# A change to a kernel

A Trainium2 kernel in raw Bass. Each change is traced through the code before it is run; then its result is given, and at the end why.

## The kernel

This version passes the check below. Parts that the changes do not touch are left out, as marked.

~~~python
from contextlib import ExitStack
import concourse.bass as bass
from concourse import mybir
F32 = mybir.dt.float32
F32R = mybir.dt.float32r
ALU = mybir.AluOpType
ACT = mybir.ActivationFunctionType
AX_X = mybir.AxisListType.X
P = 128
BANK = 512
FIRST = 4
EPS = 1e-5
class SbufMap:
    def __init__(self, nc, offset):
        self.nc, self.at = nc, offset
    def tensor(self, name, shape, dtype=F32):
        size = 4
        for n in shape[1:]:
            size *= n
        got = self.nc.alloc_sbuf_tensor_at(name, shape, dtype, offset=self.at)
        self.at += (size + 31) // 32 * 32
        assert self.at <= self.nc.sbuf_usable_end, name
        return got
def as_f32(tile):
    return tile.bitcast(F32)
def interleave(big, small, lead, rate):
# ... lines 27 to 29 left out
    while big or small:
        order += small[:rate]
        del small[:rate]
# ... lines 33 to 59 stand in the diff
    for b in range(4):
        under = SbufMap(nc, place.at)
# ... lines 62 to 64 left out
    q_hi, q_lo, k_hi, k_lo = ([place.tensor(f"{name}0", [P, L], F32R)] for name in ("q_hi", "q_lo", "k_hi", "k_lo"))
    for name, tiles in (("q_hi", q_hi), ("q_lo", q_lo), ("k_hi", k_hi), ("k_lo", k_lo)):
# ... lines 67 to 70 left out
    q32 = place.tensor("q32", [P, L])
    v_raw = place.tensor("v_raw", [P, JB, P])
    assert place.at == shared["nt_at"] + 8 * L * 4
# ... lines 74 to 83 stand in the diff
    first_rstd = [place.tensor(f"first_rstd{k}", [P, 1]) for k in range(FIRST)]
    first_neg_mean = [place.tensor(f"first_neg_mean{k}", [P, 1]) for k in range(FIRST)]
    first_shift = [place.tensor(f"first_shift{k}", [P, 1]) for k in range(FIRST)]
    gamma_col = place.tensor("gamma_col", [P, 1])
    stats = [place.tensor(f"stats{b}", [P, 12]) for b in range(2)]
    mean_var = [place.tensor(f"mean_var{b}", [P, 2]) for b in range(2)]
# ... lines 90 to 99 left out
    scores, attended = shared["scores"], shared["attended"]
# ... lines 101 to 107 stand in the diff
    s_negmean = sem("s_negmean")
    s_q32, s_qhi, s_qlo = sem("s_q32"), sem("s_qhi"), sem("s_qlo")
# ... lines 110 to 112 left out
    s_pthi, s_ptlo = sem("s_pthi"), sem("s_ptlo")
# ... lines 114 to 122 stand in the diff
    s_f_n = [sem(f"s_f_n{k}") for k in range(FIRST)]
    s_turn, s_hi, s_lo = shared["s_turn"], shared["s_hi"], shared["s_lo"]
    first_n = shared["first_n"]
# ... lines 126 to 128 left out
    def quarter_in(h, n, j, parity, lag):
        back = (j - lag) // JB
        at = (j - lag) % JB
        if isinstance(h, int) and h + back < 0 or isinstance(h, int) and h + back >= heads:
            return None
# ... lines 134 to 142 stand in the diff
        slot(heads - 1, (heads - 1) * JB, 1, False, True)
        return heads, heads * JB
    def sync(sp):
        def rows_of(h):
            return bass.ts(h, P)
        def load_x(h):
            sp.dma_start(x_raw[:], x[rows_of(h), :]).then_inc(s_x_in, 16)
        def load_k(h):
            sp.dma_start(k_raw[:], ctx[rows_of(h), :]).then_inc(s_k_in, 16)
# ... lines 152 to 154 left out
        def load_v_native(h, parity):
# ... lines 156 to 163 stand in the diff
            for pair in range(2):
# ... lines 165 to 168 left out
        def send_gain(h, half):
            sp.wait_ge(s_gain, h * 2 + half + 1)
            sp.dma_start(scratch[bass.ds(h * 2 + half, 1), :].rearrange("a (p j) -> (a p) j", p=P),
# ... lines 172 to 186 stand in the diff
            known = isinstance(h, int)
            if not first:
                gather(h - 1, n - JB, 1, 1 - parity)
# ... lines 190 to 205 stand in the diff
        load_v(0)
        for tile, dram in shared["loads"]:
            sp.dma_start(tile, dram).then_inc(s_pre, 16)
# ... lines 209 to 212 left out
        load_v_native(0, 0)
# ... lines 214 to 239 stand in the diff
            nc.gpsimd.tensor_tensor(q_scale[b][:], var_scaled[b][:], minus_half[:], ALU.pow).then_inc(s_qscale, 1)
            pool.wait_ge(s_negmean, h + 1)
            pool.wait_ge(s_qscale, h + 1)
            nc.gpsimd.tensor_tensor(q_shift[b][:], neg_mean[b][:], q_scale[b][:], ALU.mult).then_inc(s_qshift, 1)
        def low_keys(h, b):
            pool.wait_ge(s_khi, h + 1)
            nc.gpsimd.tensor_tensor(k_lo[b][:], k_raw[:], as_f32(k_hi[b][:]), ALU.subtract).then_inc(s_klo, 1)
# ... lines 247 to 255 stand in the diff
            count, half, q, _, parity = quarter
            keys = slice(*QUARTER_KEYS[q])
            pool.wait_ge(s_pthi, count + 1)
            nc.gpsimd.tensor_tensor(pt_lo[2 * parity + half][:, :, keys, :], pt[2 * parity + half][:, :, keys, :],
# ... lines 260 to 270 stand in the diff
            pool.wait_ge(s_f_rstd, k + 1)
# ... lines 272 to 290 stand in the diff
                    first_factor(0)
        nc.gpsimd.memset(minus_half[:], -0.5).then_inc(s_const, 1)
        nc.gpsimd.memset(shared["zero_col"][:], 0.0).then_inc(s_const, 1)
        nc.gpsimd.memset(ident[:], 0.0).then_inc(s_const, 1)
        pool.wait_ge(s_const, 3)
        nc.gpsimd.affine_select(out=ident[:], in_=ident[:], compare_op=ALU.not_equal, fill=1.0, base=0,
                                pattern=[[-1, P]], channel_multiplier=1).then_inc(s_const, 1)
# ... lines 298 to 300 left out
        for j in range(JB):
# ... lines 302 to 319 stand in the diff
        def high_probs(quarter):
            if quarter is None:
                return
            count, half, q, head, parity = quarter
# ... lines 324 to 329 left out
        def load_x(h):
            act.dma_start(x_raw[:], x[rows_of(h), :]).then_inc(s_x_in, 16)
        def load_k(h):
            act.dma_start(k_raw[:], ctx[rows_of(h), :]).then_inc(s_k_in, 16)
        def load_v(h):
            act.dma_start(v_raw[:, 0:SPLIT, :], ctx_t[rows_of(h), 0:SPLIT * P].rearrange("p (b d) -> p b d", d=P)
                         ).then_inc(s_v_in, 16)
# ... lines 337 to 345 stand in the diff
                act.wait_ge(s_blocks, s - 1)
            nc.scalar.activation(probs[j % 2][:], scores[j % 2][:], ACT.Exp, bias=neg_max[:, j:j + 1],
                                 accum_out=row_sum[b][:, j:j + 1]).then_inc(s_exp, 1)
        def queries(h, b):
            act.wait_ge(s_qshift, h + 1)
            if not (isinstance(h, int) and h == 0):
                act.wait_ge(s_qlo, h)
# ... lines 353 to 383 left out
        def slot(h, n, parity, first, last):
            known = isinstance(h, int)
            more = not (known and h + 2 >= heads)
            for j in range(JB):
# ... lines 388 to 403 left out
                if j == 5 and more:
                    act.wait_ge(s_q32, h + 2)
                    load_x(h + 2)
                if j == 5 and not first:
# ... lines 408 to 421 stand in the diff
                if last and j == 7:
# ... lines 423 to 427 left out
        def first_high(u):
            act.wait_ge(s_turn, u + 1)
            nc.scalar.activation(shared["nt_hi"][first_place(u)], first_turned[u % 2], ACT.Copy).then_inc(s_hi, 1)
        for j in range(4):
            high_probs(quarter_in(h, n, j, 0, HIGH_LAG))
            if j == 1:
                normalise_first(1)
# ... lines 435 to 446 stand in the diff
            if not (isinstance(s, int) and s < 2):
                pe.wait_ge(s_exp, s - 1)
            queries = slice(j * P, (j + 1) * P)
            for i, (q, k) in enumerate(((q_hi, k_hi), (q_hi, k_lo), (q_lo, k_hi))):
                if j == 0 and i == 0:
                    pe.wait_ge(s_qhi, h + 1)
# ... lines 453 to 457 left out
                for c in range(2):
                    last = mm(scores[j % 2][:, c * BANK:(c + 1) * BANK], q[b][:, queries],
                              k[b][:, c * BANK:(c + 1) * BANK], start=(i == 0), stop=(i == 2))
            last.then_inc(s_scores, 1)
        def attended_products(quarter):
# ... lines 463 to 465 left out
            at = 2 * b + half
            pe.wait_ge(s_ptlo, count + 1)
            if q == 0:
                if half == 0:
# ... lines 470 to 476 stand in the diff
                    v = v_lo if i == 2 else v_hi
                    moved = pt_lo[at][:, :, key, :] if i == 1 else hi[half][q][:, :, key - first_key, :]
# ... lines 479 to 496 left out
        pe.wait_ge(s_const, 4)
        h, n = over_heads(pe, slot)
        for j in range(JB):
            attended_products(quarter_in(h, n, j, 0, LAG))
# ... lines 501 to 515 stand in the diff
            nc.vector.tensor_reduce(neg_max[:, j:j + 1], scores[j % 2][:], AX_X, ALU.max,
# ... lines 517 to 523 left out
        def statistics(h, b, c):
            if c == 0:
                dve.wait_ge(s_x_in, h * 16 + 16)
            nc.vector.bn_stats(stats[b][:, 6 * c:6 * c + 6],
                               x_raw[:, c * BANK:(c + 1) * BANK]).then_inc(s_stat, 1)
        def variance(h, b):
            nc.vector.bn_aggr(mean_var[b][:], stats[b][:]).then_inc(s_stats, 1)
            dve.wait_ge(s_stats, h + 1)
            nc.vector.tensor_scalar(neg_mean[b][:], mean_var[b][:, 0:1], -1.0, None, ALU.mult).then_inc(s_negmean, 1)
            nc.vector.tensor_scalar(var_scaled[b][:], mean_var[b][:, 1:2], EPS, float(P),
                                    ALU.add, ALU.mult).then_inc(s_var, 1)
        def inverse_sums(h, half, b):
# ... lines 536 to 541 stand in the diff
                nc.vector.bn_stats(stats[k % 2][:, 6 * c:6 * c + 6],
                                   first_n[k][:, c * BANK:(c + 1) * BANK]).then_inc(s_f_stat, 1)
            dve.wait_ge(s_f_stat, 2 * k + 2)
            nc.vector.bn_aggr(first_mean_var[k][:], stats[k % 2][:]).then_inc(s_f_stats, 1)
            dve.wait_ge(s_f_stats, k + 1)
            nc.vector.tensor_scalar(first_neg_mean[k][:], first_mean_var[k][:, 0:1], -1.0, None,
                                    ALU.mult).then_inc(s_f_var, 1)
            nc.vector.tensor_scalar(first_var_eps[k][:], first_mean_var[k][:, 1:2], EPS, None,
                                    ALU.add).then_inc(s_f_var, 1)
        def low_first(u):
            dve.wait_ge(s_hi, u + 1)
            at = first_place(u)
# ... lines 554 to 560 stand in the diff
                    dve.wait_ge(s_stat, h * 2 + 4)
                if j == 0 and not first:
# ... lines 563 to 570 stand in the diff
                    inverse_sums(h, 0, parity)
                if j in (0, 1) and not last:
# ... lines 573 to 603 stand in the diff
    groups = tiles // GT
    KB = D // P
    E = shared["w2_raw"].shape[2]
# ... lines 607 to 612 left out
    w2_both = shared["w2_both"]
    w2_raw, b1_col, b2_row = shared["w2_raw"], shared["b1_col"], shared["b2_row"]
    place = SbufMap(nc, shared["end"])
    home = shared["first_n"]
# ... lines 617 to 622 left out
    low, after = SbufMap(nc, place.at), SbufMap(nc, place.at)
    hidden = [place.tensor(f"hidden{b}", [P, BANK]) for b in range(2)]
# ... lines 625 to 632 stand in the diff
    ident, minus_half = shared["ident"], shared["minus_half"]
    stats = place.tensor("stats2", [P, 12])
    mean_var = [place.tensor(f"mean_var2{k}", [P, 2]) for k in range(GT)]
    var_eps = [place.tensor(f"var_eps{k}", [P, 1]) for k in range(GT)]
    rstd = [place.tensor(f"rstd{k}", [P, 1]) for k in range(GT)]
    logit_part = place.tensor("logit_part", [P, GT, E])
    logits = place.tensor("logits", [P, GT, E])
# ... lines 640 to 645 left out
    assert place.at <= shared["top_at"]
    work, lt_ps, l_ps, y_ps = (shared[name] for name in ("work", "lt_ps", "l_ps", "y_ps"))
# ... lines 648 to 654 stand in the diff
    s_squares, s_nhi, s_nlo = sem("s_squares"), sem("s_nhi"), sem("s_nlo")
# ... lines 656 to 665 left out
    s_y, s_yadd = [sem(f"s_y{b}") for b in range(2)], sem("s_yadd")
# ... lines 667 to 674 left out
    def gathered(k):
# ... lines 676 to 684 stand in the diff
    v_ready = len(chunks)
    chunks += [(u_raw[:, k, :], u_hi[:, k, :], u_lo[:, k, :]) for k in range(RB)]
    def chunks_at(e):
        return range(2 * e + 1, min(2 * e + 3, len(chunks)))
    def weights_loaded(eng, n):
        if n == 0:
            eng.wait_ge(shared["s_w1_low"], 16 * len(shared["w1_low_loads"]))
        if n in shared["w1_high_firsts"]:
            eng.wait_ge(shared["s_w1_high"][shared["w1_high_firsts"].index(n)], 16)
        if n == KB:
            eng.wait_ge(shared["s_v_all"], 16 * len(shared["v_loads"]))
        if n == v_ready:
# ... lines 697 to 703 stand in the diff
                sp.wait_ge(s_out[b], g * 32 + (i // 4) * 16)
            sp.dma_start(result[b][:], x1[bass.ts(g * GT + i // 2, P), i % 2 * BANK:(i % 2 + 1) * BANK]
                         ).then_inc(s_res[b], 16)
# ... lines 707 to 718 left out
        def spread_alpha(g, r):
# ... lines 720 to 723 left out
            for e in range(2):
                sp.dma_start(alpha_wide[r % 2][64 * e:64 * e + 64, :],
                             alphas[bass.ds(g * E + (2 * r + e), 1), :].rearrange("a n -> (a n)")
# ... lines 727 to 746 stand in the diff
            for r in range(RB):
                spread_alpha(g, r)
            store(g, 0)
            for i in range(1, 5):
                if not last and i < 3:
                    gather(g, i + 1)
                store(g, i)
# ... lines 754 to 760 stand in the diff
            sp.wait_ge(s_out[b], groups * 32)
    def gpsimd(pool):
# ... lines 763 to 788 stand in the diff
                                 bias=b1_col[:, e:e + 1]).then_inc(s_relu, 1)
            act.wait_ge(s_relu, g * KB + (e + 1))
            nc.scalar.activation(ht_hi[e % 2][:], hidden[e % 2][:], ACT.Copy).then_inc(s_hhi, 1)
        def high_gated(g, r):
            act.wait_ge(s_gated, g * RB + (r + 1))
            nc.scalar.activation(gt_hi[:, r, :], gated[:, r, :], ACT.Copy).then_inc(s_ghi, 1)
        def high_n(g, k):
            if k == 0:
                act.wait_ge(s_v, g * RB + RB)
            act.wait_ge(s_n_in[k], g * GATHERS + GATHERS)
            nc.scalar.activation(tokens_of(nt_hi, k), gathered(k), ACT.Copy).then_inc(s_nhi, 1)
        def slot(g, first, last):
# ... lines 801 to 807 stand in the diff
            act.wait_ge(s_centred, g + 1)
            nc.scalar.activation(e_logits[:], centred[:], ACT.Exp).then_inc(s_exp, 1)
            act.wait_ge(s_at_turn, g + 1)
            nc.scalar.activation(alpha_t[:], lt_ps[0:GT * E, 0:P], ACT.Copy).then_inc(s_at, 1)
            for r in range(RB):
                high_gated(g, r)
# ... lines 814 to 823 stand in the diff
        def hidden_products(g, e):
            def product(k, i):
                if k == 0 and i == 0:
                    if e == 0 and isinstance(g, int) and g == 0:
                        pe.wait_ge(s_lo, LEAD)
# ... lines 829 to 919 left out
    def low_weights(n, dve):
        raw, hi, lo = chunks[n]
        dve.wait_ge(s_whi, n + 1)
        nc.vector.tensor_tensor(lo, raw, as_f32(hi), ALU.subtract).then_inc(s_wlo, 1)
    def vector_first(dve):
        dve.wait_ge(s_w2, 1)
        nc.vector.tensor_tensor(w2_both[:, :, E:2 * E], w2_raw[:], as_f32(w2_both[:, :, 0:E]),
                                ALU.subtract).then_inc(s_w2, 1)
# ... lines 928 to 935 stand in the diff
        def variance(g, k):
            nc.vector.bn_aggr(mean_var[k][:], stats[:]).then_inc(s_stats, 1)
# ... lines 938 to 943 stand in the diff
        def turn_squares(g, k, first):
# ... lines 945 to 980 left out
        def add_residual(g, i):
            dve.wait_ge(s_y[i % 2], g * GT + (i // 2 + 1))
            dve.wait_ge(s_res[i % 4], g * 32 + (i // 4 * 16 + 16))
            nc.vector.tensor_tensor(result[i % 4][:], y_ps[i % 2], result[i % 4][:],
                                    ALU.add).then_inc(s_yadd, 1)
        def slot(g, first, last):
            for e in range(KB):
# ... lines 988 to 990 left out
                if e in STATISTICS_AT and not last:
                    k = STATISTICS_AT.index(e)
                    statistics(g, k)
                    dve.wait_ge(s_stat, g * (2 * GT) + (2 * k + 2))
                if e in NORMALISED_AT and not last:
                    normalise(g, NORMALISED_AT.index(e))
                if e in SQUARES_AT and not last:
                    turn_squares(g, SQUARES_AT.index(e), first)
                low_hidden(g, e)
# ... lines 1000 to 1005 stand in the diff
# ... lines 1006 to 1009 left out
            for i in range(2 * GT):
                add_residual(g, i)
# ... lines 1012 to 1022 stand in the diff
    place = SbufMap(nc, (nc.sbuf_base + 31) // 32 * 32)
    shared = {
        "w2_raw": place.tensor("w2_raw", [P, KB, E]),
        "w2_both": place.tensor("w2_both", [P, KB, 2 * E], F32R),
        "b1_col": place.tensor("b1_col", [P, KB]),
        "b2_row": place.tensor("b2_row", [P, E]),
        "ident": place.tensor("ident", [P, P]),
# ... lines 1030 to 1045 left out
    shared["first_n"] = [place.tensor(f"first_n{k}", [P, D]) for k in range(FIRST)]
# ... lines 1047 to 1063 left out
    with ExitStack() as stack:
        def sem(name):
# ... lines 1066 to 1074 stand in the diff
        attended = shared["attended"] = [psum(f"attended{b}", [P, BANK]) for b in range(2)]
        halves = [slice(c * BANK, (c + 1) * BANK) for c in range(2)]
        shared["turned"] = [tile[:] for tile in spare]
        shared["spare"] = [tile[:].rearrange("p k n -> p (k n)") for tile in spare]
        shared["work"] = [scores[1][:, half] for half in halves]
# ... lines 1080 to 1110 stand in the diff
    from concourse.bass_utils import run_bass_kernel_spmd
    x = np.asarray(inputs["x"])
    ctx = np.asarray(inputs["ctx_2048"])
    B, S, D = x.shape
    heads = B * S // P
    U, V = np.asarray(inputs["L0_ffn_U"]), np.asarray(inputs["L0_ffn_V"])
    experts, _, rank = U.shape
    ctx_t = ctx.reshape(heads, P, 2, 2, D // P, P // 4).transpose(0, 5, 3, 2, 4, 1)
# ... lines 1119 to 1134 left out
    args = [nc.dram_tensor(name, a.shape, mybir.dt.from_np(a.dtype), kind="ExternalInput").ap()
            for name, a in arrays.items()]
    args.append(nc.dram_tensor("out", (B * S, D), F32, kind="ExternalOutput").ap())
# ... lines 1138 to 1140 left out
~~~

## The check

Each version is built for the chip and then run in the instruction-level simulator with its race detector on. The run must end, and the outputs must be finite and agree with the reference within bounds. A version can fail by a data race, a semaphore race, a deadlock, NaN or inf, wrong values, a read of memory that it has not written, or a refusal by the build. The simulator fills memory that was never written with NaN and refuses most reads of bytes that still belong to an earlier tile.

## Change 1, to the kernel above

~~~diff
--- before.py
+++ after.py
@@ -33,27 +33,26 @@
         order += big[:1]
         del big[:1]
     return order
-def attention(nc, sem, x, ctx, ctx_t, gamma, x1, scratch, shared):
+def attention(nc, sem, x, ctx, ctx_t, gamma, att, x1, scratch, shared):
     rows, L = x.shape
     heads = rows // P
     JB = L // P
     HALF = JB // 2
-    SPLIT = 5
+    SPLIT = 6
     NAT = JB - SPLIT
     QB = 4
     SB = P // QB
     LAG = 12
     LOW_LAG = 10
     HIGH_LAG = 9
-    QUARTER_KEYS = ((0, 1), (1, 2), (2, 3), (3, 5))
+    QUARTER_KEYS = ((0, 1), (1, 2), (2, 4), (4, 6))
     assert L == 2 * BANK and HALF * P == BANK
     place = SbufMap(nc, shared["loaded_at"])
     pb = [place.tensor(f"pb{b}", [P, QB * JB, HALF, SB]) for b in range(2)]
     hi = [[place.tensor(f"pt_hi{b}_{q}", [P, QB, hi_k - lo_k, P], F32R) for q, (lo_k, hi_k) in
            enumerate(QUARTER_KEYS)] for b in range(1)]
     top = SbufMap(nc, shared["top_at"])
-    x1_out = [top.tensor(f"x1_out{b}", [P, BANK]) for b in range(2)]
-    hi.append([(top if q < 2 else place).tensor(f"pt_hi1_{q}", [P, QB, hi_k - lo_k, P], F32R)
+    hi.append([(top if q < 3 else place).tensor(f"pt_hi1_{q}", [P, QB, hi_k - lo_k, P], F32R)
                for q, (lo_k, hi_k) in enumerate(QUARTER_KEYS)])
     assert place.at == shared["loaded_end"]
     pt, pt_lo = [], []
@@ -74,10 +73,10 @@
     v_hi = [place.tensor(f"v_hi{b}", [P, SPLIT, P], F32R) for b in range(2)]
     v_lo = [place.tensor(f"v_lo{b}", [P, SPLIT, P], F32R) for b in range(2)]
     v_nat = [place.tensor(f"v_nat{b}", [P, NAT, P]) for b in range(2)]
-    x_res = place.tensor("x_res", [P, L])
+    x_half = place.tensor("x_half", [P, BANK])
     probs = [place.tensor(f"probs{b}", [P, L]) for b in range(2)]
-    gain_row = [place.tensor(f"gain_row{b}", [P, BANK]) for b in range(2)]
-    scaled = [place.tensor(f"scaled{b}", [P, BANK]) for b in range(2)]
+    gain_row = place.tensor("gain_row", [P, BANK])
+    att_out = [place.tensor(f"att_out{b}", [P, BANK]) for b in range(2)]
     first_in_order = [place.tensor("first_in_order0", [P, L])] + shared["first_n"][:FIRST - 1]
     first_mean_var = [place.tensor(f"first_mean_var{k}", [P, 2]) for k in range(FIRST)]
     first_var_eps = [place.tensor(f"first_var_eps{k}", [P, 1]) for k in range(FIRST)]
@@ -101,7 +100,7 @@
     first_turned = shared["turned"]
     s_gamma = sem("s_gamma")
     s_x_in, s_k_in, s_v_in, s_vn_in = sem("s_x_in"), sem("s_k_in"), sem("s_v_in"), sem("s_vn_in")
-    s_res_in = [sem(f"s_res_in{b}") for b in range(2)]
+    s_res_in = sem("s_res_in")
     s_pre = shared["s_pre"]
     s_stat, s_stats, s_var, s_qscale, s_qshift = (sem("s_stat"), sem("s_stats"), sem("s_var"), sem("s_qscale"),
                                                   sem("s_qshift"))
@@ -114,9 +113,9 @@
     s_pv = shared["s_pv"]
     s_inv, s_gain = sem("s_inv"), sem("s_gain")
     s_gain_out = [sem(f"s_gain_out{b}") for b in range(2)]
-    s_gain_in = [sem(f"s_gain_in{b}") for b in range(2)]
-    s_scaled, s_added = sem("s_scaled"), shared["s_added"]
-    s_x1, s_const = shared["s_x1"], shared["s_const"]
+    s_gain_in, s_scaled, s_added = sem("s_gain_in"), sem("s_scaled"), sem("s_added")
+    s_att_out = shared["s_att_out"]
+    s_att, s_const = shared["s_att"], shared["s_const"]
     s_f_in = [sem(f"s_f_in{k}") for k in range(FIRST)]
     s_f_stat, s_f_stats, s_f_var, s_f_rstd = sem("s_f_stat"), sem("s_f_stats"), sem("s_f_var"), sem("s_f_rstd")
     s_f_shift = sem("s_f_shift")
@@ -134,9 +133,9 @@
         return n + (j - lag), at // 4, at % 4, h + back, (parity + back) % 2
     def over_heads(eng, slot):
         slot(0, 0, 0, True, False)
-        for h in range(1, 4):
+        for h in range(1, FIRST + 2):
             slot(h, h * JB, h % 2, False, False)
-        with eng.Fori(2, heads // 2 - 1) as pair:
+        with eng.Fori(FIRST // 2 + 1, heads // 2 - 1) as pair:
             slot(pair * 2, pair * (2 * JB), 0, False, False)
             slot(pair * 2 + 1, pair * (2 * JB) + JB, 1, False, False)
         slot(heads - 2, (heads - 2) * JB, 0, False, False)
@@ -156,8 +155,8 @@
             sp.dma_start(v_nat[parity][:], ctx_t[rows_of(h), SPLIT * P:].rearrange("p (b d) -> p b d", d=P)
                          ).then_inc(s_vn_in, 16)
         def load_residual(h, b):
-            half = slice(b * BANK, (b + 1) * BANK)
-            sp.dma_start(x_res[:, half], x[rows_of(h), half]).then_inc(s_res_in[b], 16)
+            sp.wait_ge(s_added, h * 2 + b)
+            sp.dma_start(x_half[:], x[rows_of(h), b * BANK:(b + 1) * BANK]).then_inc(s_res_in, 16)
         def gather(h, n, half, parity):
             sp.wait_ge(s_blocks, n + 4 * half + 4)
             dst = pt[2 * parity + half]
@@ -172,15 +171,21 @@
                           gain[half][:]).then_inc(s_gain_out[half], 16)
         def spread_gain(h, half):
             sp.wait_ge(s_gain_out[half], h * 16 + 16)
-            sp.dma_start(gain_row[half][:], scratch[bass.ds(h * 2 + half, 1), :].rearrange("a n -> (a n)")
-                          .partition_broadcast(P)).then_inc(s_gain_in[half], 16)
-        def store_x1(h, b):
-            sp.wait_ge(s_added, h * 2 + b + 1)
-            sp.dma_start(x1[rows_of(h), b * BANK:(b + 1) * BANK], x1_out[b][:]).then_inc(s_x1[b], 16)
+            sp.wait_ge(s_scaled, h * 2 + half)
+            sp.dma_start(gain_row[:], scratch[bass.ds(h * 2 + half, 1), :].rearrange("a n -> (a n)")
+                         .partition_broadcast(P)).then_inc(s_gain_in, 16)
+        def store_attended(h, b):
+            if isinstance(h, int) and h < FIRST:
+                sp.wait_ge(s_added, h * 2 + b + 1)
+                dst = x1
+            else:
+                sp.wait_ge(s_att_out, h * 2 + b + 1)
+                dst = att
+            sp.dma_start(dst[rows_of(h), b * BANK:(b + 1) * BANK], att_out[b][:]).then_inc(s_att[b], 16)
         def load_first(n):
             sp.wait_ge(s_scores, n)
             for b in range(2):
-                sp.wait_ge(s_x1[b], 16 * len(first_n))
+                sp.wait_ge(s_att[b], 16 * len(first_n))
             for k, tile in enumerate(first_n):
                 sp.dma_start(tile[:], x1[bass.ts(k, P), :]).then_inc(s_f_in[k], 16)
         def slot(h, n, parity, first, last):
@@ -190,16 +195,19 @@
             if last:
                 load_first(n)
             if not (known and h < 3):
-                store_x1(h - 3, 1)
+                store_attended(h - 3, 1)
+            if known and 2 <= h < FIRST + 2:
+                spread_gain(h - 2, 1)
+                load_residual(h - 2, 1)
             if not first:
                 send_gain(h - 1, 1)
-                spread_gain(h - 1, 0)
             gather(h, n, 0, parity)
             if not (known and h < 2):
-                store_x1(h - 2, 0)
+                store_attended(h - 2, 0)
             send_gain(h, 0)
-            if not first:
-                spread_gain(h - 1, 1)
+            if known and 1 <= h < FIRST + 1:
+                spread_gain(h - 1, 0)
+                load_residual(h - 1, 0)
         load_x(0)
         load_k(0)
         sp.dma_start(gamma_col[:], gamma.rearrange("a b -> (a b)").partition_broadcast(P)).then_inc(s_gamma, 16)
@@ -214,26 +222,20 @@
         h, n = over_heads(sp, slot)
         gather(h - 1, n - JB, 1, 1)
         send_gain(h - 1, 1)
-        spread_gain(h - 1, 0)
-        store_x1(h - 3, 1)
-        load_residual(h - 2, 1)
+        store_attended(h - 3, 1)
         sp.wait_ge(s_gather[0], heads * GATHERS)
         for tile, dram in shared["w1_low_loads"]:
             sp.dma_start(tile, dram).then_inc(shared["s_w1_low"], 16)
-        store_x1(h - 2, 0)
-        load_residual(h - 1, 0)
-        sp.wait_ge(s_scaled, h * 2 - 2)
-        spread_gain(h - 1, 1)
+        store_attended(h - 2, 0)
         sp.wait_ge(s_gather[1], heads * GATHERS)
         for k, (tile, dram) in enumerate(shared["w1_high_loads"]):
             sp.dma_start(tile, dram).then_inc(shared["s_w1_high"][k], 16)
-        store_x1(h - 2, 1)
-        load_residual(h - 1, 1)
-        store_x1(h - 1, 0)
+        store_attended(h - 2, 1)
+        store_attended(h - 1, 0)
         sp.wait_ge(s_pv, n)
         for tile, dram in shared["v_loads"]:
             sp.dma_start(tile, dram).then_inc(shared["s_v_all"], 16)
-        store_x1(h - 1, 1)
+        store_attended(h - 1, 1)
     def gpsimd(pool):
         def scale_of_queries(h, b):
             pool.wait_ge(s_var, h + 1)
@@ -247,9 +249,6 @@
         def low_values(h, b):
             pool.wait_ge(s_vhi, h + 1)
             nc.gpsimd.tensor_tensor(v_lo[b][:], v_raw[:, 0:SPLIT, :], as_f32(v_hi[b][:]), ALU.subtract).then_inc(s_vlo, 1)
-        def low_queries(h, b):
-            pool.wait_ge(s_qhi, h + 1)
-            nc.gpsimd.tensor_tensor(q_lo[b][:], q32[:], as_f32(q_hi[b][:]), ALU.subtract).then_inc(s_qlo, 1)
         def low_probs(quarter):
             if quarter is None:
                 return
@@ -260,11 +259,8 @@
                                     as_f32(hi[half][q][:]), ALU.subtract).then_inc(s_ptlo, 1)
         def add_residual(h, b):
             pool.wait_ge(s_scaled, h * 2 + b + 1)
-            pool.wait_ge(s_res_in[b], h * 16 + 16)
-            if not (isinstance(h, int) and h == 0):
-                pool.wait_ge(s_x1[b], h * 16)
-            nc.gpsimd.tensor_tensor(x1_out[b][:], x_res[:, b * BANK:(b + 1) * BANK], scaled[b][:],
-                                    ALU.add).then_inc(s_added, 1)
+            pool.wait_ge(s_res_in, (h * 2 + b) * 16 + 16)
+            nc.gpsimd.tensor_tensor(att_out[b][:], att_out[b][:], x_half[:], ALU.add).then_inc(s_added, 1)
         def first_factor(k):
             pool.wait_ge(s_f_var, 2 * k + 2)
             nc.gpsimd.tensor_tensor(first_rstd[k][:], first_var_eps[k][:], minus_half[:], ALU.pow).then_inc(s_f_rstd, 1)
@@ -272,19 +268,15 @@
             nc.gpsimd.tensor_tensor(first_shift[k][:], first_neg_mean[k][:], first_rstd[k][:],
                                     ALU.mult).then_inc(s_f_shift, 1)
         def slot(h, n, parity, first, last):
-            early = isinstance(h, int) and h < 2
+            own = isinstance(h, int) and 2 <= h < FIRST + 2
             for j in range(JB):
-                if j == 6 and not last:
-                    low_queries(h + 1, 1 - parity)
                 low_probs(quarter_in(h, n, j, parity, LOW_LAG))
-                if j == 0 and not (isinstance(h, int) and h < 3):
-                    add_residual(h - 3, 1)
                 if j == 2 and not last:
                     low_keys(h + 1, 1 - parity)
                 if j == 3 and not last:
                     scale_of_queries(h + 1, 1 - parity)
-                if j == 4 and not early:
-                    add_residual(h - 2, 0)
+                if j in (3, 7) and own:
+                    add_residual(h - 2, j // 4)
                 if j == 7:
                     low_values(h, parity)
                 if last and j == 6:
@@ -302,18 +294,17 @@
             if j == 0:
                 first_factor(1)
             low_probs(quarter_in(h, n, j, 0, LOW_LAG))
-            if j == 0:
-                add_residual(h - 3, 1)
-            if j == 1:
-                add_residual(h - 2, 0)
             if j in (1, 2):
                 first_factor(j + 1)
-            if j == 5:
-                add_residual(h - 2, 1)
         for j in range(2):
             low_probs(quarter_in(h + 1, n + JB, j, 1, LOW_LAG))
-        add_residual(h - 1, 0)
-        add_residual(h - 1, 1)
+    def take_attended(h, n, half, act):
+        act.wait_ge(s_pv, n + 4 * half + 4)
+        if not (isinstance(h, int) and h == 0):
+            act.wait_ge(s_att[half], h * 16)
+        nc.scalar.activation(att_out[half][:].rearrange("p (j a c) -> p a j c", j=HALF, c=SB),
+                             attended[half][:].rearrange("p (a j c) -> p a j c", j=HALF, c=SB),
+                             ACT.Copy).then_inc(s_att_out, 1)
     def scalar(act):
         def rows_of(h):
             return bass.ts(h, P)
@@ -337,9 +328,6 @@
         def load_v_native(h, parity):
             act.dma_start(v_nat[parity][:], ctx_t[rows_of(h), SPLIT * P:].rearrange("p (b d) -> p b d", d=P)
                          ).then_inc(s_vn_in, 16)
-        def load_residual(h, b):
-            half = slice(b * BANK, (b + 1) * BANK)
-            act.dma_start(x_res[:, half], x[rows_of(h), half]).then_inc(s_res_in[b], 16)
         def exps(s, j, b):
             act.wait_ge(s_max, s + 1)
             if not (isinstance(s, int) and s < 2):
@@ -408,14 +396,8 @@
                     if not (known and h < 2):
                         act.wait_ge(s_pv, n - JB)
                     load_v_native(h, parity)
-                if j == 6 and not first:
-                    if not (known and h < 2):
-                        act.wait_ge(s_added, h * 2 - 3)
-                    load_residual(h - 1, 0)
-                if j == 2 and not (known and h < 2):
-                    if not (known and h < 3):
-                        act.wait_ge(s_added, h * 2 - 4)
-                    load_residual(h - 2, 1)
+                if j in (1, 5) and not (known and h < 2):
+                    take_attended(h - 2, n - 2 * JB, j // 4, act)
                 if j == 4 and not last:
                     queries(h + 1, 1 - parity)
                     high_queries(h + 1, n + JB, 1 - parity)
@@ -435,12 +417,18 @@
             first_high(j)
             if j == 0:
                 gains(h - 1, 1)
+                take_attended(h - 2, n - 2 * JB, 0, act)
         normalise_first(2)
         normalise_first(3)
         for j in range(4, JB):
             high_probs(quarter_in(h, n, j, 0, HIGH_LAG))
             first_high(j)
+            if j == 5:
+                take_attended(h - 2, n - 2 * JB, 1, act)
         high_probs(quarter_in(h + 1, n + JB, 0, 1, HIGH_LAG))
+        take_attended(h - 1, n - JB, 0, act)
+    def scalar_end(act):
+        take_attended(heads - 1, (heads - 1) * JB, 1, act)
     def tensor(pe):
         mm = nc.tensor.matmul
         def score_products(s, j, h, b):
@@ -470,7 +458,7 @@
                     pe.wait_ge(s_vlo, h + 1)
                     pe.wait_ge(s_vn_in, h * 16 + 16)
                 if not (isinstance(h, int) and h == 0):
-                    pe.wait_ge(s_scaled, h * 2 + half - 1)
+                    pe.wait_ge(s_att_out, h * 2 + half - 1)
             first_key, end_key = QUARTER_KEYS[q]
             for key in range(first_key, end_key):
                 for i in range(3):
@@ -501,15 +489,6 @@
             turn_first(j)
         for j in range(4):
             attended_products(quarter_in(h + 1, n + JB, j, 1, LAG))
-    def scale_attended(h, n, half, dve):
-        dve.wait_ge(s_pv, n + 4 * half + 4)
-        dve.wait_ge(s_gain_in[half], h * 16 + 16)
-        if not (isinstance(h, int) and h == 0):
-            dve.wait_ge(s_added, h * 2 + half - 1)
-        nc.vector.tensor_tensor(scaled[half][:].rearrange("p (j a c) -> p a j c", j=HALF, c=SB),
-                                attended[half][:].rearrange("p (a j c) -> p a j c", j=HALF, c=SB),
-                                gain_row[half][:].rearrange("p (a c j) -> p a j c", j=HALF, c=SB),
-                                ALU.mult).then_inc(s_scaled, 1)
     def vector(dve):
         def maxima(s, j):
             dve.wait_ge(s_scores, s + 1)
@@ -536,6 +515,15 @@
             if not (isinstance(h, int) and h == 0):
                 dve.wait_ge(s_gain, h * 2 + half - 1)
             nc.vector.reciprocal(inv_sum[half][:], row_sum[b][:, half * HALF:(half + 1) * HALF]).then_inc(s_inv, 1)
+        def scale_attended(h, half):
+            dve.wait_ge(s_att_out, h * 2 + half + 1)
+            dve.wait_ge(s_gain_in, (h * 2 + half) * 16 + 16)
+            own = att_out[half][:].rearrange("p (j a c) -> p a j c", j=HALF, c=SB)
+            nc.vector.tensor_tensor(own, own, gain_row[:].rearrange("p (a c j) -> p a j c", j=HALF, c=SB),
+                                    ALU.mult).then_inc(s_scaled, 1)
+        def low_queries(h, b):
+            dve.wait_ge(s_qhi, h + 1)
+            nc.vector.tensor_tensor(q_lo[b][:], q32[:], as_f32(q_hi[b][:]), ALU.subtract).then_inc(s_qlo, 1)
         def first_statistics(k):
             dve.wait_ge(s_f_in[k], 16)
             for c in range(2):
@@ -554,7 +542,7 @@
             nc.vector.tensor_tensor(shared["nt_lo"][at], first_turned[u % 2], as_f32(shared["nt_hi"][at]),
                                     ALU.subtract).then_inc(s_lo, 1)
         def slot(h, n, parity, first, last):
-            early = isinstance(h, int) and h < 2
+            own = isinstance(h, int) and 2 <= h < FIRST + 2
             for j in range(JB):
                 maxima(n + j, j)
                 if j == 3 and not last:
@@ -563,8 +551,8 @@
                     blocks(n - 1, JB - 1, h - 1)
                 elif j > 0:
                     blocks(n + j - 1, j - 1, h)
-                if j in (2, 6) and not early:
-                    scale_attended(h - 2, n - 2 * JB, j // 4, dve)
+                if j in (3, 7) and own:
+                    scale_attended(h - 2, j // 4)
                 if j == 2 and not first:
                     inverse_sums(h - 1, 1, 1 - parity)
                 if j == 6:
@@ -573,31 +561,25 @@
                     statistics(h + 1, 1 - parity, j)
                 if j == 3 and not last:
                     variance(h + 1, 1 - parity)
+                if j == 6 and not last:
+                    low_queries(h + 1, 1 - parity)
                 if last and j in (5, 7):
                     first_statistics(j // 2 - 2)
         statistics(0, 0, 0)
         statistics(0, 0, 1)
         dve.wait_ge(s_stat, 2)
         variance(0, 0)
-        dve.wait_ge(s_qhi, 1)
-        nc.vector.tensor_tensor(q_lo[0][:], q32[:], as_f32(q_hi[0][:]), ALU.subtract).then_inc(s_qlo, 1)
+        low_queries(0, 0)
         h, n = over_heads(dve, slot)
         blocks(n - 1, JB - 1, h - 1)
-        scale_attended(h - 2, n - 2 * JB, 0, dve)
         inverse_sums(h - 1, 1, 1)
         first_statistics(2)
         first_statistics(3)
         dve.wait_ge(s_vlo, h)
-        for u in range(4):
+        for u in range(2 * FIRST):
             low_first(u)
-        scale_attended(h - 2, n - 2 * JB, 1, dve)
-        for u in range(4, 2 * FIRST):
-            low_first(u)
-        scale_attended(h - 1, n - JB, 0, dve)
-    def vector_end(dve):
-        scale_attended(heads - 1, (heads - 1) * JB, 1, dve)
-    return sync, gpsimd, scalar, tensor, vector, vector_end
-def mixture(nc, sem, x1, alphas, shared, out):
+    return sync, gpsimd, scalar, tensor, vector, scalar_end
+def mixture(nc, sem, x, att, x1, scratch, alphas, shared, out):
     rows, D = x1.shape
     tiles = rows // P
     GT = BANK // P
@@ -625,8 +607,12 @@
     ht_lo = [low.tensor(f"ht_lo{b}", [P, BANK], F32R) for b in range(2)]
     logits_t = after.tensor("logits_t", [2 * E, BANK])
     assert place.at == under.at
+    lent = SbufMap(nc, place.at)
     gt_hi = place.tensor("gt_hi", [P, RB, BANK], F32R)
+    gain_wide = lent.tensor("gain_wide", [P, D])
+    x_wide = [lent.tensor(f"x_wide{b}", [P, D]) for b in range(2)]
     alpha_wide = [place.tensor(f"alpha_wide{b}", [P, BANK]) for b in range(2)]
+    assert place.at == lent.at
     alpha_t = place.tensor("alpha_t", [GT * E, P])
     top = SbufMap(nc, shared["top_at"])
     result = [top.tensor(f"result{b}", [P, BANK]) for b in range(4)]
@@ -648,7 +634,8 @@
     value_ps = shared["spare"] + work
     s_u_in = sem("s_u_in")
     s_w2, s_whi, s_wlo = sem("s_w2"), sem("s_whi"), sem("s_wlo")
-    s_xin = [sem(f"s_xin{b}") for b in range(2)]
+    s_xin, s_gain_wide, s_mult, s_sum, s_x1 = sem("s_xin2"), sem("s_gain_wide"), sem("s_mult"), sem("s_sum"), sem("s_x1")
+    s_x_wide = [sem(f"s_x_wide{b}") for b in range(2)]
     s_stat, s_stats, s_var, s_rstd, s_normed = (sem("s_stat2"), sem("s_stats2"), sem("s_var2"),
                                                 sem("s_rstd"), sem("s_normed"))
     s_turn, s_lo = shared["s_turn"], shared["s_lo"]
@@ -676,9 +663,9 @@
         return home[k][:].rearrange("p (a k c) -> p a k c", a=4, c=32)
     def tokens_of(nt, k):
         return nt[:, :, k * P:(k + 1) * P].rearrange("p k (a c) -> p a k c", c=32)
-    STATISTICS_AT = (1, 2, 5, 6)
-    NORMALISED_AT = (2, 3, 6, 7)
-    SQUARES_AT = (3, 4)
+    STATISTICS_AT = (2, 3)
+    NORMALISED_AT = (3, 4)
+    SQUARES_AT = (4, 5)
     cols = [slice(e * P, (e + 1) * P) for e in range(KB)]
     chunks = [(w1_raw[:, :, c], w1_hi[:, :, c], w1_lo[:, :, c]) for c in cols]
     chunks += [(v_raw[:, k:k + 2, :], v_hi[:, k:k + 2, :], v_lo[:, k:k + 2, :]) for k in range(0, KB, 2)]
@@ -697,7 +684,19 @@
             eng.wait_ge(s_u_in, 16)
     def sync(sp):
         def load(t, k):
-            sp.dma_start(home[k][:], x1[bass.ts(t, P), :]).then_inc(s_xin[k % 2], 16)
+            sp.dma_start(home[k][:], att[bass.ts(t, P), :]).then_inc(s_xin, 16)
+        def load_gain(t, g, k):
+            if not (isinstance(g, int) and g == 0 and k == 0):
+                sp.wait_ge(s_mult, g * GT + k)
+            sp.dma_start(gain_wide[:], scratch[bass.ts(t, 2), :].rearrange("a n -> (a n)")
+                         .partition_broadcast(P)).then_inc(s_gain_wide, 16)
+        def load_x(t, g, k):
+            if k >= 2:
+                sp.wait_ge(s_sum, g * GT + (k - 1))
+            sp.dma_start(x_wide[k % 2][:], x[bass.ts(t, P), :]).then_inc(s_x_wide[k % 2], 16)
+        def store_x1(t, g, k):
+            sp.wait_ge(s_sum, g * GT + (k + 1))
+            sp.dma_start(x1[bass.ts(t, P), :], home[k][:]).then_inc(s_x1, 16)
         def load_residual(g, i):
             b = i % 4
             if not (isinstance(g, int) and g == 0 and i < 4):
@@ -727,20 +726,34 @@
                              .partition_broadcast(64)).then_inc(s_wide[r % 2], 16)
         def slot(g, first, last):
             if not last:
+                t = g * GT + GT
+                if not first:
+                    sp.wait_ge(s_y[1], g * GT)
+                load_gain(t, g, 0)
+                for k in range(2):
+                    load_x(t + k, g, k)
                 for k in range(2):
                     if first:
                         sp.wait_ge(s_turn, LEAD)
                     else:
                         sp.wait_ge(s_n_in[k + 2], g * GATHERS)
-                    load(g * GT + (GT + k), k)
+                    load(t + k, k)
                 if first:
-                    sp.wait_ge(shared["s_pv"], tiles * KB)
                     sp.dma_start(u_raw[:], shared["u_dram"]).then_inc(s_u_in, 16)
+                load_gain(t + 1, g, 1)
+                store_x1(t, g, 0)
+                load_x(t + 2, g, 2)
+                load_gain(t + 2, g, 2)
+                store_x1(t + 1, g, 1)
+                load_x(t + 3, g, 3)
                 gather(g, 0)
                 gather(g, 1)
                 for k in range(2, GT):
                     sp.wait_ge(s_n_in[k - 2], g * GATHERS + GATHERS)
-                    load(g * GT + (GT + k), k)
+                    load(t + k, k)
+                load_gain(t + 3, g, 3)
+                store_x1(t + 2, g, 2)
+                store_x1(t + 3, g, 3)
             for i in range(4):
                 load_residual(g, i)
             store_alpha(g)
@@ -754,7 +767,7 @@
                 load_residual(g, i + 3)
             for i in range(5, 2 * GT):
                 store(g, i)
-        for s in shared["s_x1"]:
+        for s in shared["s_att"]:
             sp.wait_ge(s, 16 * tiles)
         over_groups(sp, slot)
         for b in range(4):
@@ -763,26 +776,43 @@
         def factor(g, k):
             pool.wait_ge(s_var, g * GT + (k + 1))
             nc.gpsimd.tensor_tensor(rstd[k][:], var_eps[k][:], minus_half[:], ALU.pow).then_inc(s_rstd, 1)
+        def scale_and_add(g, k):
+            pool.wait_ge(s_xin, (g * GT + k) * 16 + 16)
+            pool.wait_ge(s_gain_wide, (g * GT + k) * 16 + 16)
+            halves = home[k][:].rearrange("p (h j q) -> p h j q", h=2, q=P)
+            nc.gpsimd.tensor_tensor(halves, halves, gain_wide[:].rearrange("p (h q j) -> p h j q", h=2, q=P),
+                                    ALU.mult).then_inc(s_mult, 1)
+            pool.wait_ge(s_x_wide[k % 2], g * 32 + (k // 2 * 16 + 16))
+            pool.wait_ge(s_mult, g * GT + (k + 1))
+            nc.gpsimd.tensor_tensor(home[k][:], home[k][:], x_wide[k % 2][:], ALU.add).then_inc(s_sum, 1)
         def low_n(g, k):
             pool.wait_ge(s_nhi, g * GT + (k + 1))
             nc.gpsimd.tensor_tensor(tokens_of(nt_lo, k), gathered(k), as_f32(tokens_of(nt_hi, k)),
                                     ALU.subtract).then_inc(s_nlo, 1)
         def slot(g, first, last):
             if not last:
-                for k in range(GT):
-                    factor(g, k)
+                for pair in range(2):
+                    for k in range(2 * pair, 2 * pair + 2):
+                        scale_and_add(g, k)
+                    for k in range(2 * pair, 2 * pair + 2):
+                        factor(g, k)
                 for k in range(GT):
                     low_n(g, k)
         over_groups(pool, slot)
+    def high_weights(n, act):
+        raw, hi, lo = chunks[n]
+        weights_loaded(act, n)
+        nc.scalar.activation(hi, raw, ACT.Copy).then_inc(s_whi, 1)
+    def scalar_first(act):
+        act.wait_ge(shared["s_pre"], 16 * len(shared["loads"]))
+        nc.scalar.activation(w2_both[:, :, 0:E], w2_raw[:], ACT.Copy).then_inc(s_w2, 1)
+        act.wait_ge(shared["s_pv"], KB * (tiles - 1))
+        high_weights(0, act)
     def scalar(act):
-        def split_weights(n):
-            raw, hi, lo = chunks[n]
-            weights_loaded(act, n)
-            nc.scalar.activation(hi, raw, ACT.Copy).then_inc(s_whi, 1)
         def high_hidden(g, e):
             act.wait_ge(s_hidden, g * KB + (e + 1))
             if isinstance(g, int) and g == 0 and e == 0:
-                act.wait_ge(shared["s_added"], 2 * tiles)
+                act.wait_ge(shared["s_att_out"], 2 * tiles)
             if not (isinstance(g, int) and g == 0 and e < 2):
                 act.wait_ge(s_route, g * KB + (e - 1))
             nc.scalar.activation(hidden[e % 2][:], work[e % 2], ACT.Relu,
@@ -801,7 +831,7 @@
             for e in range(KB):
                 if first:
                     for n in chunks_at(e):
-                        split_weights(n)
+                        high_weights(n, act)
                 high_hidden(g, e)
             act.wait_ge(s_route, g * KB + KB)
             nc.scalar.activation(logits_t[:], lt_ps[0:2 * E, :], ACT.Copy).then_inc(s_lt_out, 1)
@@ -814,10 +844,6 @@
             if not last:
                 for k in range(GT):
                     high_n(g, k)
-        act.wait_ge(shared["s_pre"], 16 * len(shared["loads"]))
-        nc.scalar.activation(w2_both[:, :, 0:E], w2_raw[:], ACT.Copy).then_inc(s_w2, 1)
-        act.wait_ge(shared["s_pv"], KB * (tiles - 1))
-        split_weights(0)
         over_groups(act, slot)
     def tensor(pe):
         mm = nc.tensor.matmul
@@ -928,8 +954,7 @@
         low_weights(0, dve)
     def vector(dve):
         def statistics(g, k):
-            b = k % 2
-            dve.wait_ge(s_xin[b], g * 32 + (k // 2 * 16 + 16))
+            dve.wait_ge(s_sum, g * GT + (k + 1))
             for c in range(2):
                 nc.vector.bn_stats(stats[:, 6 * c:6 * c + 6],
                                    home[k][:, c * BANK:(c + 1) * BANK]).then_inc(s_stat, 1)
@@ -938,6 +963,7 @@
             dve.wait_ge(s_stats, g * GT + (k + 1))
             nc.vector.tensor_scalar(var_eps[k][:], mean_var[k][:, 1:2], EPS, None, ALU.add).then_inc(s_var, 1)
         def normalise(g, k):
+            dve.wait_ge(s_x1, (g * GT + k) * 16 + 16)
             dve.wait_ge(s_rstd, g * GT + (k + 1))
             nc.vector.tensor_scalar(home[k][:], home[k][:], mean_var[k][:, 0:1], rstd[k][:],
                                     ALU.subtract, ALU.mult).then_inc(s_normed, 1)
@@ -1000,6 +1026,13 @@
                 if e in STATISTICS_AT and not last:
                     variance(g, k)
             softmax(g)
+            if not last:
+                for k in (2, 3):
+                    statistics(g, k)
+                    dve.wait_ge(s_stat, g * (2 * GT) + (2 * k + 2))
+                    variance(g, k)
+                for k in (2, 3):
+                    normalise(g, k)
             gate(g, 0)
             gate(g, 1)
             low_gated(g, 0)
@@ -1012,11 +1045,12 @@
                 if i < 2 and not last:
                     turn_squares(g, i + 2, first)
         over_groups(dve, slot)
-    return sync, gpsimd, scalar, tensor, vector, vector_first
+    return sync, gpsimd, scalar, tensor, vector, scalar_first, vector_first
 def cross_attention_and_mixture(nc, x, ctx, ctx_t, gamma, u_t, v_t, w1, b1_t, w2, b2, out):
     D, KR = v_t.shape
     E = w2.shape[1]
     KB, RB = D // P, KR // P
+    att = nc.dram_tensor("attended_rows", tuple(x.shape), F32, kind="Internal").ap()
     x1 = nc.dram_tensor("x1", tuple(x.shape), F32, kind="Internal").ap()
     alphas = nc.dram_tensor("alphas", (x.shape[0] // BANK * E, BANK), F32, kind="Internal").ap()
     scratch = nc.dram_tensor("gains", (2 * x.shape[0] // P, BANK), F32, kind="Internal").ap()
@@ -1066,9 +1100,9 @@
             return stack.enter_context(nc.semaphore(name))
         def psum(name, shape):
             return stack.enter_context(nc.psum_tensor(name, shape, F32))
-        for name in ("s_pre", "s_const", "s_pv", "s_added", "s_turn", "s_hi", "s_lo", "s_w1_low", "s_v_all"):
+        for name in ("s_pre", "s_const", "s_pv", "s_att_out", "s_turn", "s_hi", "s_lo", "s_w1_low", "s_v_all"):
             shared[name] = sem(name)
-        shared["s_x1"] = [sem(f"s_x1{b}") for b in range(2)]
+        shared["s_att"] = [sem(f"s_att{b}") for b in range(2)]
         shared["s_w1_high"] = [sem(f"s_w1_high{k}") for k in range(len(shared["w1_high_loads"]))]
         scores = shared["scores"] = [psum(f"scores{b}", [P, 2 * BANK]) for b in range(2)]
         spare = [psum(f"spare{b}", [P, 4, P]) for b in range(2)]
@@ -1080,31 +1114,32 @@
         shared["lt_ps"] = scores[0][:, halves[0]]
         shared["l_ps"] = scores[0][:, halves[1]].rearrange("p (i n) -> p i n", n=P)
         shared["y_ps"] = [tile[:] for tile in attended]
-        parts = (attention(nc, sem, x, ctx, ctx_t, gamma, x1, scratch, shared), mixture(nc, sem, x1, alphas, shared, out))
+        *attention_parts, scalar_end = attention(nc, sem, x, ctx, ctx_t, gamma, att, x1, scratch, shared)
+        *mixture_parts, scalar_first, vector_first = mixture(nc, sem, x, att, x1, scratch, alphas, shared, out)
         block = stack.enter_context(nc.Block())
         @block.sync
         def _(sp):
-            for sync, *_ in parts:
-                sync(sp)
+            attention_parts[0](sp)
+            mixture_parts[0](sp)
         @block.gpsimd
         def _(pool):
-            for _, gpsimd, *_ in parts:
-                gpsimd(pool)
+            attention_parts[1](pool)
+            mixture_parts[1](pool)
         @block.scalar
         def _(act):
-            for _, _, scalar, *_ in parts:
-                scalar(act)
+            attention_parts[2](act)
+            scalar_first(act)
+            scalar_end(act)
+            mixture_parts[2](act)
         @block.tensor
         def _(pe):
-            for *_, tensor, _, _ in parts:
-                tensor(pe)
+            attention_parts[3](pe)
+            mixture_parts[3](pe)
         @block.vector
         def _(dve):
-            (*_, attention_vector, attention_end), (*_, mixture_vector, mixture_first) = parts
-            attention_vector(dve)
-            mixture_first(dve)
-            attention_end(dve)
-            mixture_vector(dve)
+            attention_parts[4](dve)
+            vector_first(dve)
+            mixture_parts[4](dve)
 def kernel(**inputs):
     import numpy as np
     import concourse.bacc as bacc
~~~

### Trace

1. Hunks in order.
- Key split: `SPLIT` 5 to 6, with `QUARTER_KEYS` changed to match; `x1_out` dropped; `hi[1]` q<3 moves to `top`.
- Buffers: `x_half`, single `gain_row` and `att_out[2]` replace `x_res`, `scaled` and the gain pair.
- Semaphores: single `s_res_in` and `s_gain_in`; new `s_att_out` and `s_att[2]`.
- `over_heads`: static heads 1..5, then `Fori(FIRST // 2 + 1, ...)`.
- sync: `load_residual`, `spread_gain`, and `store_attended`, which picks x1 or att; tail shortened.
- gpsimd: in-place `add_residual` for heads 0..3 only; `low_queries` leaves for DVE.
- scalar: `take_attended` evacuates PSUM; `scalar_end`.
- tensor: bank reuse waits on `s_att_out`.
- vector: in-place `scale_attended` for heads 0..3.
- mixture: `gain_wide` and `x_wide` lie over `gt_hi` and `alpha_wide`; new `load_gain`, `load_x`, `store_x1`, `scale_and_add`; statistics and normalise move. Block assembly follows.

2. Key split. Quarter widths are 1, 1, 2, 2, total 6 = SPLIT, and NAT = 2. `hi[1]` has q 0..2 in `top`: 1+1+2 key blocks, each QB*P*4 = 2048 B, so 8192 B. The old top use was 2 blocks (4096 B) plus `x1_out` (4096 B), also 8192 B. The `place` side is policed by `assert place.at == shared["loaded_end"]`. Old: pt_hi0 5 blocks + pt_hi1 3 blocks = 8. New: 6 + 2 = 8. This closes.

3. PSUM evacuation. `take_attended` waits `s_pv >= n + 4*half + 4`, and PE reuse waits `s_att_out >= h*2 + half - 1`. For head 1 half 0 that is 1, the evacuation of (0,0). The ScalarE output is fp32 SBUF from one PSUM input, which is legal. Closed.

4. Early heads, no-deadlock trace at slot 2. SP runs `spread_gain(0, 1)`, waiting `s_scaled >= 1`. DVE produces it at slot 2, j = 3, after ACT's evacuation at j = 1 and the gain load from slot 1. `load_residual(0, 1)` waits `s_added >= 1`, from Pool j = 3. DVE performs the scaling before `variance(h + 1)` in the same j, so Pool's `scale_of_queries` gets its `s_var` too. At the end of slot 2, `load_residual(1, 0)` waits `s_added >= 2`, from Pool j = 7. No cycle shows.

5. Which stores go where? The target is chosen by `if isinstance(h, int) and h < FIRST`. Head k half 0 is stored in slot k+2, and half 1 in slot k+3 through `store_attended(h - 3, 1)`. Head 0: slots 2 and 3. Head 2: slots 4 and 5. Head 3 half 0: slot 5, static, `s_added >= 7`, target x1. Head 3 half 1: slot 6.

6. Is slot 6 static? `for h in range(1, FIRST + 2)` gives 1..5. Then `Fori(3, heads // 2 - 1)` starts with h = pair*2 = 6, a runtime value. So `h - 3` is not an int although it equals 3. The input `ctx_2048` is reshaped to `heads` blocks of 128 rows; if 2048 is its sequence length, heads is at least 16 and pair runs 3..6 or further. The shapes themselves are not printed, so this is only likely.

7. Follow slot 6. The dynamic branch waits `s_att_out >= 3*2+1+1 = 8` and writes `att[rows_of(3), 512:1024]`. The required `s_added >= 8` is absent. `att_out[1]` at that time is modified in place by DVE (`s_scaled` 8) and then by Pool `add_residual(3, 1)` in slot 5, j = 7, which increments `s_added` to 8.

8. Does another wait order Pool's add before this DMA read? SP first does `gather(5, 40, 1, 1)`, waiting `s_blocks >= 48`. DVE's blocks(47) comes after its slot 5, j = 7 scaling, so the scaling is covered. Pool is reached only through PE: score 48, whose `maxima` DVE issues before blocks(47), may depend on attended quarter 47-12 = 35, whose `s_ptlo` Pool makes at step 45, j = 5. Pool's add comes at step 47, after that. `low_values(5)` follows the add, but PE needs `s_vlo` for head 5 only at step 52. The last `load_residual(3, 1)` waits `s_added >= 7`. Nothing printed covers the eighth add. The DMA read of `att_out[1]` and Pool's write are unordered: a data race.

9. The next writer shares the flaw. `take_attended(4, ..., 1)` waits `s_att[1] >= 64`, met by that premature store, so ScalarE's write is not ordered behind Pool's add either.

10. Consequence for x1. `load_first` reads `x1[bass.ts(3, P), :]`, waiting `s_att[b] >= 64`. The count is met, but columns 512..1023 of tile 3 were never written to x1; they went to att. Unwritten DRAM would enter `first_statistics(3)`. This is later, at the last slot.

11. Gains in DRAM. `send_gain` increments `s_gain_out[half]`. The only printed waiter is `spread_gain`, now called for heads 0..3. The tail used to wait for heads*16 through `spread_gain(h - 1, 1)`; that call is gone. Mixture's `load_gain` reads `scratch` rows of tiles 4 onwards and waits only `s_mult`. Omitted `gains` lines may wait for the previous head before reusing `gain`, but no further head follows the last one, and `s_gain_out` is local to attention. The entry wait on `s_att` counts other DMAs, not the gain DMA. The Trainium skill's DMA page states that a DMA reading what an earlier one wrote needs its completion semaphore, the same queue not sufficing. The last head's gain rows are therefore likely a second unordered pair, whatever heads is.

12. Lent space. 4096 + 2*4096 = 12288 B, held equal to `gt_hi` plus `alpha_wide` by `assert place.at == lent.at`. Refill in slot g waits `s_y[1] >= g*GT`, the last product of the prior group, PE completing matmuls in order. Alpha spreading follows `store_x1(t + 3, g, 3)`, which waits the fourth `s_sum`. Closed.

13. Mixture data flow. `scale_and_add` waits att rows, gain, x rows and its own `s_mult` before adding; all operands are SBUF, legal for GpSimd. Single `s_xin` has two loads in flight at once (k = 0 and 1), and `s_xin >= 16` can be met by mixed completions: the skill warns that a shared semaphore then does not prove the first landed. A further possible fault, later than slot 6.

14. Ranking. First met: the slot 6 store of head 3 half 1 against Pool's add, both unordered and misdirected. Later come the unwritten half of x1 tile 3, the shared `s_xin`, and perhaps the unawaited gain DMA. The forecast is a data race.

Verdict before the run: it fails with a data race (chance of passing: 6 in 100).

### Result

The version failed with a data race.

~~~text
RaceCondition: Single-core race (core 0)
READ(att_out1_112) without proper synchronization with prior op WRITE(att_out1_112) which is Pool instruction #81, but this READ is only synchronized with Pool instructions through #78. The current op is SDMA packets on HWDGE queue of SP (qSPDynamicHW) engines 0,1,2,3,4,5,6,7,8,9,10,11,12,13,14,15 (#140 on engine 0).
Prior Instruction I-1202 :  PL TensorTensor wait:S[s_res_in]>=128 out=[dt.float32@att_out1_112_set:[[512, 128], [1, 512]]] in=[dt.float32@att_out1_112_set:[[512, 128], [1, 512]], dt.float32@x_half_107_set:[[512, 128], [1, 512]]] op=AluOpType.add  update:S[s_added]++1
Current Instruction I-418 :  SP DMACopy out=[dt.float32@attended_rows_set:R[SP_tmp_416][[1024, 128], [1, 512]], R64[SP_bcreg1_lo:SP_bcreg1_hi]] in=[dt.float32@att_out1_112_set:[[512, 128], [1, 512]], R64[SP_bcreg1_lo:SP_bcreg1_hi]] queue=qSPDynamicHW mode=Copy oob_is_err=True cce_op=AluOpType.bypass single_packet=False ant_dge_precooked=True  update:S[s_att1]+=16
~~~

## Trying a fix

Steps 6 to 8 found it: the message's SP read of `att_out1_112`, incrementing `s_att1`, lacks Pool #81 (`s_res_in` 128, head 3 half 1); only #78 is covered. Static heads through 7 supply branch and destination. Step 11's gain wait is added, and step 13's counters, `s_x1` included, are mended too.

~~~diff
--- before.py
+++ after.py
@@ -134,7 +134,7 @@
     def over_heads(eng, slot):
         slot(0, 0, 0, True, False)
-        for h in range(1, FIRST + 2):
+        for h in range(1, FIRST + 4):
             slot(h, h * JB, h % 2, False, False)
-        with eng.Fori(FIRST // 2 + 1, heads // 2 - 1) as pair:
+        with eng.Fori(FIRST // 2 + 2, heads // 2 - 1) as pair:
             slot(pair * 2, pair * (2 * JB), 0, False, False)
             slot(pair * 2 + 1, pair * (2 * JB) + JB, 1, False, False)
@@ -237,4 +237,6 @@
             sp.dma_start(tile, dram).then_inc(shared["s_v_all"], 16)
         store_attended(h - 1, 1)
+        for s in s_gain_out:
+            sp.wait_ge(s, heads * 16)
     def gpsimd(pool):
         def scale_of_queries(h, b):
@@ -635,5 +637,7 @@
     s_u_in = sem("s_u_in")
     s_w2, s_whi, s_wlo = sem("s_w2"), sem("s_whi"), sem("s_wlo")
-    s_xin, s_gain_wide, s_mult, s_sum, s_x1 = sem("s_xin2"), sem("s_gain_wide"), sem("s_mult"), sem("s_sum"), sem("s_x1")
+    s_gain_wide, s_mult, s_sum = sem("s_gain_wide"), sem("s_mult"), sem("s_sum")
+    s_xin = [sem(f"s_xin{b}") for b in range(2)]
+    s_x1 = [sem(f"s_x1{b}") for b in range(2)]
     s_x_wide = [sem(f"s_x_wide{b}") for b in range(2)]
     s_stat, s_stats, s_var, s_rstd, s_normed = (sem("s_stat2"), sem("s_stats2"), sem("s_var2"),
@@ -685,5 +689,5 @@
     def sync(sp):
         def load(t, k):
-            sp.dma_start(home[k][:], att[bass.ts(t, P), :]).then_inc(s_xin, 16)
+            sp.dma_start(home[k][:], att[bass.ts(t, P), :]).then_inc(s_xin[k % 2], 16)
         def load_gain(t, g, k):
             if not (isinstance(g, int) and g == 0 and k == 0):
@@ -697,5 +701,5 @@
         def store_x1(t, g, k):
             sp.wait_ge(s_sum, g * GT + (k + 1))
-            sp.dma_start(x1[bass.ts(t, P), :], home[k][:]).then_inc(s_x1, 16)
+            sp.dma_start(x1[bass.ts(t, P), :], home[k][:]).then_inc(s_x1[k % 2], 16)
         def load_residual(g, i):
             b = i % 4
@@ -778,5 +782,5 @@
             nc.gpsimd.tensor_tensor(rstd[k][:], var_eps[k][:], minus_half[:], ALU.pow).then_inc(s_rstd, 1)
         def scale_and_add(g, k):
-            pool.wait_ge(s_xin, (g * GT + k) * 16 + 16)
+            pool.wait_ge(s_xin[k % 2], g * 32 + (k // 2 * 16 + 16))
             pool.wait_ge(s_gain_wide, (g * GT + k) * 16 + 16)
             halves = home[k][:].rearrange("p (h j q) -> p h j q", h=2, q=P)
@@ -813,5 +817,6 @@
             act.wait_ge(s_hidden, g * KB + (e + 1))
             if isinstance(g, int) and g == 0 and e == 0:
-                act.wait_ge(shared["s_att_out"], 2 * tiles)
+                for s in shared["s_att"]:
+                    act.wait_ge(s, 16 * tiles)
             if not (isinstance(g, int) and g == 0 and e < 2):
                 act.wait_ge(s_route, g * KB + (e - 1))
@@ -964,5 +969,5 @@
             nc.vector.tensor_scalar(var_eps[k][:], mean_var[k][:, 1:2], EPS, None, ALU.add).then_inc(s_var, 1)
         def normalise(g, k):
-            dve.wait_ge(s_x1, (g * GT + k) * 16 + 16)
+            dve.wait_ge(s_x1[k % 2], g * 32 + (k // 2 * 16 + 16))
             dve.wait_ge(s_rstd, g * GT + (k + 1))
             nc.vector.tensor_scalar(home[k][:], home[k][:], mean_var[k][:, 0:1], rstd[k][:],
~~~

Static slot 6 makes head 3's last store wait for `s_added` 8 and write x1. Two counters each for `s_xin` and `s_x1` separate transfers in flight together; gain writes are awaited before mixture reads. `high_hidden` now waits for the `att_out` stores. New risks are a head count below twelve, and another overlap between moved attention buffers and early weight writes in left-out layout lines. Passing is somewhat more likely than not. Chance of passing: 62 in 100.

The patched version passed the check.

The run confirms that the patched version passes in the simulator; it was not run on a chip. The static slots cure the fault, at the price of two more unrolled heads. The gain wait and the split counters were not tested alone. The `s_att` wait in `high_hidden` may be more order than needed. An assertion of `heads >= 12` in `over_heads` would guard the new unrolling.

## Why change 1 failed

The deciding rule is in the code: a Python `isinstance` test cannot recognise a loop register whose value is 3. Before the change `store_x1` had no such branch: for each head it waited `s_added` and wrote `x1`, so a runtime h did no harm. A chip would be harmed too: the store may read before the add, and columns 512 to 1023 of `x1` tile 3 stay unwritten, yet `load_first` reads them (not run).

The trace in hindsight. The forecast was right, and step 7 decided it with the missing `s_added` count of 8. The message settles step 6's doubt: the loop does run.

Step 8's "Pool is reached only through PE" is false: SP itself waits `s_added >= 7`, and ScalarE's `queries(6)` waits `s_qshift >= 7`. Both counts come from Pool instructions before the eighth add, so the step's conclusion stands.

Step 9 is false: ScalarE's write is ordered behind Pool's add. In slot 6 ScalarE runs `queries(7)` at j = 4, which waits `s_qshift >= 8`. Pool makes that count at j = 3 of slot 6, after the add at j = 7 of slot 5, and `take_attended(4, ..., 1)` comes only at j = 5.

Step 11 has a false detail: "waits only `s_mult`"; at `g == 0 and k == 0` `load_gain` itself waits on nothing. Its "second unordered pair, whatever heads is" rested in part on left-out lines. The patched version adds the wait on `s_gain_out`, but no run tests that wait alone.

Step 13's shared `s_xin` was not reached in the failing run. By the code it is a fault: the increments of the load for k = 1 are ordered neither after Pool's first wait nor after the increments which that wait counts. The trace did not name the same sharing in `s_x1`, on which two `store_x1` transfers can be in flight while `normalise` waits for the first one's count. The patched version splits both, again without a run of its own.

To carry over. When a helper picks its semaphore or destination by `isinstance(h, int) and h < FIRST` and is called with a lag such as `h - 3`, check that the unrolled slots reach `FIRST - 1` plus the largest lag before the runtime loop starts.
